# A change to a kernel

A Trainium2 kernel in raw Bass. Each change is traced through the code before it is run; then its result is given, and at the end why.

## The inputs

From the reference program:

~~~python
kernel_name = 'mk_vit_tower_d1_tok_img768_r4_a7be16'
~~~

The reference program's inputs, by name, type and shape:

~~~text
x: float32 [64, 3, 224, 224]
L0_tok_ln1_g: float32 [768]
L0_tok_ln1_b: float32 [768]
L0_tok_W: float32 [768, 192]
L0_tok_b: float32 [192]
L0_tok_ln2_g: float32 [192]
L0_tok_ln2_b: float32 [192]
L0_attn_w_qkv: float32 [576, 192]
L0_attn_b_qkv: float32 [576]
L0_attn_w_proj: float32 [192, 192]
L0_attn_b_proj: float32 [192]
L0_ffn_ln1_g: float32 [192]
L0_ffn_ln1_b: float32 [192]
L0_ffn_in_w: float32 [576, 192]
L0_ffn_in_b: float32 [576]
L0_ffn_out_w: float32 [192, 192]
L0_ffn_out_b: float32 [192]
L0_ffn_mlp_w1: float32 [192, 768]
L0_ffn_mlp_b1: float32 [768]
L0_ffn_mlp_w2: float32 [768, 192]
L0_ffn_mlp_b2: float32 [192]
L0_ffn_ln2_g: float32 [192]
L0_ffn_ln2_b: float32 [192]
L0_ffn_gate_w: float32 [4, 192]
L0_ffn_gate_b: float32 [4]
L0_ffn_exp_w1: float32 [4, 192, 768]
L0_ffn_exp_b1: float32 [4, 768]
L0_ffn_exp_w2: float32 [4, 768, 192]
L0_ffn_exp_b2: float32 [4, 192]
~~~

## The kernel

This version passes the check below. Parts that the changes do not touch are left out, as marked.

~~~python
import itertools
from contextlib import ExitStack
import concourse.bass as bass
from concourse import mybir
ALU = mybir.AluOpType
ACT = mybir.ActivationFunctionType
AX = mybir.AxisListType
F32 = mybir.dt.float32
F16 = mybir.dt.float16
EPS = 1e-5
WSCALE = 16.0
RSQRT_OPS = 2
COUNT_NAMES = itertools.count()
def wait(eng, sem, value):
    if not isinstance(value, int) or value > 0:
        eng.wait_ge(sem, value)
# ... lines 17 to 20 left out
def waits(eng, *counts):
    with ExitStack() as ctx:
        known = []
        for sem, value in counts:
            if not isinstance(value, int):
                reg = ctx.enter_context(eng.register(f"count{next(COUNT_NAMES)}"))
                eng.reg_mov(reg, value)
                value = reg
            known.append((sem, value))
        for sem, value in known:
            wait(eng, sem, value)
def attention_phase(nc, name, src, res, dst, w_qkv, b_qkv, w_proj, b_proj, head_major, affine, heads=12, spent=None):
    n_tok, dim = src.shape
# ... lines 34 to 36 left out
    NU = n_tok // unit_t
# ... lines 38 to 58 left out
    with ExitStack() as ctx:
        def sb(label, shape, dt):
            return ctx.enter_context(nc.sbuf_tensor(f"{name}_{label}", shape, dt))
        def ps(label, shape, dt=F32):
            return ctx.enter_context(nc.psum_tensor(f"{name}_{label}", shape, dt))
        def sem(label):
            return ctx.enter_context(nc.semaphore(f"{name}_{label}"))
# ... lines 66 to 79 left out
        gcol = sb("gcol", [128, 2], F32)
        bcol = sb("bcol", [128, 2], F32)
# ... lines 82 to 117 left out
        w_in = sem("w_in")
# ... lines 119 to 127 left out
        xn_s = sem("xn_s")
# ... lines 129 to 146 left out
        st_s = sem("st_s")
# ... lines 148 to 158 left out
        out_s = sem("out_s")
        OUTS, NORM, REC = 4, 5, 64
        LAG = {"W": 5, "X": 4, "L": 3, "P": 2, "M": 1, "C": 0, "O": -1, "Y": -2, "Z": -3}
        USES = {
# ... lines 163 to 166 left out
        def last_reader(use, step):
            order = [u for u in USES if BANK[u] == BANK[use]]
            for back in range(1, 4 * len(order)):
                at = order.index(use) - back
                _, kind, s, per_unit, this = USES[order[at % len(order)]]
# ... lines 172 to 175 left out
        def steps(eng, body):
            def kinds(s):
                return {k for k, lag in LAG.items() if 0 <= s + lag < NU}
            first, last = 5, NU - 6
            pairs_n = max(0, (last - first + 1) // 2)
            for s in range(-5, min(first, NU + 3)):
                body(s, s % 2, kinds(s))
            stop = first + 2 * pairs_n
            if pairs_n > 0:
                with eng.Fori(0, pairs_n) as i:
                    body(2 * i + first, first % 2, set(LAG))
                    body(2 * i + first + 1, (first + 1) % 2, set(LAG))
            for s in range(stop, NU + 3):
                body(s, s % 2, kinds(s))
# ... lines 190 to 199 left out
        def _(sp):
# ... lines 201 to 209 left out
            else:
                sp.dma_start(wraw[:, :, 0:dim], w_rows).then_inc(w_in, 16)
                sp.dma_start(wraw[:, :, dim:256], w_rows[:, :, 128:dim]).then_inc(w_in, 16)
                sp.dma_start(bq[:], b_qkv[0:4 * rows_q].rearrange("(m p) -> p m", p=rows_q),
                             allow_slow_non_contiguous=True).then_inc(w_in, 16)
# ... lines 215 to 229 left out
            def step(s, par, kinds):
# ... lines 231 to 241 left out
                if "O" in kinds:
                    u, b = s - 1, (par + 1) % 2
                    waits(sp,
# ... lines 245 to 247 left out
                if "L" in kinds and twice:
                    u = s + 3
                    wait(sp, xx_s, 4 * (u + 1))
                    sp.dma_start(r_rows[:, bass.ds(u * 4, 4), :], xx[:]).then_inc(res_s, 16)
                if "C" in kinds:
                    place_maxima(s, par, 1)
                if "W" in kinds:
                    u, b = s + 5, (par + 1) % 2
                    waits(sp,
                          (xn_s, NORM * (u - 1)),
                          (stat_s, 4 * (u - 1) + 1),
                          *(((xx_s, 4 * (u - 1)),) if twice else ()))
                    sp.dma_start(xin[b][:], g_rows[:, bass.ds(u * 4, 4), :]).then_inc(x_in, 16)
                if "P" in kinds:
                    load_stacks(s + 2, par, 0, 0)
                if "O" in kinds:
                    u = s - 1
                    waits(sp,
# ... lines 266 to 270 left out
                if "O" in kinds:
                    u = s - 1
                    waits(sp,
# ... lines 274 to 282 left out
                if "O" in kinds:
                    u, b = s - 1, (par + 1) % 2
                    waits(sp,
                          (xo_s, OUTS * (u - 1) + 1),
                          *(((res_s, 16 * (u + 1)),) if twice else ()))
                    sp.dma_start(xres[b][:], r_rows[:, bass.ds(u * 4, 4), :]).then_inc(xres_s, 16)
            def store_parts(u, b, which):
                waits(sp,
                      (ql_s, 4 * u + 2 * which + 2),
                      *((stk_s[which][a], 32 * (u - 1)) for a in range(2)))
                for slot, t in enumerate((qkh, qkl, qkh) if which else (qkh, qkh, qkl)):
                    sp.dma_start(qk_scr[b, which, slot].rearrange("(m p) t -> p m t", p=rows_q),
                                 t[:, 2 * which:2 * which + 2, :]).then_inc(scr_s[which], 16)
            def load_stacks(u, b, a, which):
                cols = slice(a * tok, (a + 1) * tok)
                waits(sp,
                      (st_s, SLOTS * (u - 2) + (a + 1) * pairs),
                      (scr_s[which], 48 * (u + 1)),
                      (stk_s[which][a], 32 * u))
                rows = qk_scr[b, which, :, :, cols].rearrange("s (d p j) t -> j (s d) p t", j=2, d=hd)
                for j in range(2):
                    dest = (kst if which else qst)[b][64 * j:64 * j + STACK, :, a, 0:tok]
                    sp.dma_start(dest, rows[j]).then_inc(stk_s[which][a], 16)
            def place_maxima(u, b, a):
                waits(sp,
# ... lines 308 to 312 left out
            steps(sp, step)
            sp.wait_ge(out_s, 16 * NU)
# ... lines 315 to 317 left out
        def _(pool):
# ... lines 319 to 330 left out
            def step(s, par, kinds):
                if "X" in kinds:
                    u = s + 4
                    at, var = SCALE_OPS * u, mv[:, :, 1]
                    scale, shift = scales[par], shifts[par]
                    wait(pool, mv_s, 4 * (u + 1))
                    pool.tensor_tensor(scale[:, 0, :], var, eps[:], ALU.add).then_inc(scale_s, 1)
                    pool.wait_ge(scale_s, at + 1)
                    n = 1
                    if twice:
                        pool.tensor_tensor(scale[:, 1, :], scale[:, 0, :], eps[:], ALU.mult).then_inc(scale_s, 1)
                        pool.wait_ge(scale_s, at + 2)
                        pool.tensor_tensor(scale[:, 1, :], scale[:, 1, :], var, ALU.add).then_inc(scale_s, 1)
                        pool.wait_ge(scale_s, at + 3)
                        n = 2
                    pool.tensor_tensor(scale[:, 0:n, :], scale[:, 0:n, :],
                                       minus_half[:, 0:4 * n].rearrange("p (n t) -> p n t", n=n), ALU.pow).then_inc(scale_s, 1)
                    pool.wait_ge(scale_s, at + SCALE_OPS - 2)
                    for i in range(n):
                        ins = pool.tensor_tensor(shift[:, i, :], scale[:, i, :], mv[:, :, 0], ALU.mult)
                    ins.then_inc(scale_s, 1)
                    pool.wait_ge(scale_s, at + SCALE_OPS - 1)
                    pool.tensor_tensor(shift[:, 0:n, :], shift[:, 0:n, :],
                                       minus_one[:, 0:4 * n].rearrange("p (n t) -> p n t", n=n), ALU.mult).then_inc(scale_s, 1)
                    wait(pool, xt_s, 2 * u)
                    if twice:
                        wait(pool, res_s, 16 * u)
                    pool.wait_ge(scale_s, at + SCALE_OPS)
                    pool.tensor_tensor(settled[:], eps[:], eps[:], ALU.add)
                    for t in range(4):
                        pool.tensor_scalar(xn[:, t, 0:dim], xin[par][:, t, :], scale[:, n - 1, t:t + 1], shift[:, n - 1, t:t + 1],
                                           ALU.mult, ALU.add).then_inc(xn_s, 1)
                    pool.wait_ge(xn_s, NORM * u + 4)
                    pool.tensor_tensor(xn[:, :, dim:256], xn[:, :, 128:dim],
                                       ones[0:half_t, 0:tail].unsqueeze(1).to_broadcast([half_t, 4, tail]), ALU.mult).then_inc(xn_s, 1)
                    if twice:
                        for t in range(4):
                            pool.tensor_scalar(xx[:, t, :], xin[par][:, t, :], scale[:, 0, t:t + 1], shift[:, 0, t:t + 1],
                                               ALU.mult, ALU.add).then_inc(xx_s, 1)
                if "O" in kinds:
                    u, b = s - 1, (par + 1) % 2
                    wait(pool, pr_s, OUTS * (u - 1))
                    wait(pool, rec_s, REC * (u + 1))
                    for g in range(3):
                        pool.tensor_tensor(cn[b][:, g, :], ctxs[b][:, g, :], rec[:, g, :], ALU.mult).then_inc(cn_s, 1)
            steps(pool, step)
# ... lines 377 to 379 left out
        def _(act):
            act.wait_ge(w_in, 16 * n_w_loads)
# ... lines 382 to 384 left out
            else:
                act.wait_ge(consts, 9)
                for part in range(2):
                    act.mul(bspread[:, part, :], ones[:], bcol[:, part:part + 1]).then_inc(w_f, 1)
# ... lines 389 to 394 left out
            if affine is not None:
                act.wait_ge(w_f, 6)
                for part in range(2):
                    act.mul(wg[:, part, :], wf[:, part, :], gcol[:, part:part + 1]).then_inc(w_f, 1)
            def step(s, par, kinds):
                for k in range(SLOTS):
                    if k in (0, 2) and "O" in kinds:
                        context(s - 1, (par + 1) % 2, 4 + k // 2)
                    if "L" in kinds:
                        u, b = s + 3, (par + 1) % 2
                        if k in (4, 6):
                            high_part(u, b, k // 2 - 2)
                        if k in (9, 11):
                            high_rows(u, (k - 9) // 2)
                    if k in (4, 6, 8, 10) and "C" in kinds:
                        context(s, par, k // 2 - 2)
                    if k in (5, 7) and "P" in kinds:
                        high_rows(s + 2, (k - 1) // 2)
                    if "C" in kinds:
                        wait(act, pv_s, GROUPS * s + (k - PT) // 2 + 1)
                        wait(act, st_s, SLOTS * s + k + 1)
                        act.activation(pt[k % PT][:].rearrange("p j a t -> p j (a t)"), st_ps[0:half_t, :, 0:unit_t],
                                       ACT.Exp, scale=sm_scale).then_inc(exp_s, 1)
                    if k == 2 and "C" in kinds:
                        maxima_row(s, 1)
                    if k == 8 and "M" in kinds:
                        maxima_row(s + 1, 0)
            def high_rows(u, m):
                wait(act, scr_s[m // 2], 48 * u)
                wait(act, qk_s, 4 * u + m + 1)
                act.activation(qkh[:, m, :], misc[BANK[f"QK{m}"]][0:rows_q, 0:unit_t], ACT.Identity,
# ... lines 426 to 439 left out
            steps(act, step)
        @block.vector
        def _(dve):
# ... lines 443 to 458 left out
            if affine is not None:
                dve.wait_ge(b_ps, 1)
                dve.scalar_tensor_tensor(out=bq16[:], in0=bq[:], scalar=WSCALE, in1=misc[0][0:rows_q, 0:4],
                                         op0=ALU.mult, op1=ALU.add).then_inc(w_ok, 1)
                dve.wait_ge(b_ps, 2)
                dve.scalar_tensor_tensor(out=bv16[:].rearrange("p h d -> p (h d)"), in0=bv[:], scalar=WSCALE,
                                         in1=misc[1][0:half_t, 0:dim], op0=ALU.mult, op1=ALU.add).then_inc(w_ok, 1)
            def step(s, par, kinds):
                for k in range(SLOTS):
                    if k == 0 and "C" in kinds:
                        maxima(s, SLOTS - 1)
                    if k > 0 and "M" in kinds:
                        maxima(s + 1, k - 1)
                    if k == 0 and "C" in kinds:
                        negated_maxima(s, 1)
                    if k == 6 and "M" in kinds:
                        negated_maxima(s + 1, 0)
                    if k == 6 and "O" in kinds:
                        u = s - 1
                        wait(dve, is_s, 16 * u)
                        wait(dve, sum_s, 16 * (u + 1))
                        dve.reciprocal(inv[:], sums[:]).then_inc(inv_s, 1)
                    if k in (1, 4) and "M" in kinds:
                        values(s + 1, (par + 1) % 2, k // 4)
                    if k in (5, 7) and "P" in kinds:
                        low_rows(s + 2, (k - 1) // 2)
                    if "L" in kinds:
                        if k in (9, 11):
                            low_rows(s + 3, (k - 9) // 2)
                        if k in (3, 5):
                            low_part(s + 3, (par + 1) % 2, (k - 3) // 2)
                    if k in (2, 7, 9, 11) and "Y" in kinds:
                        out_rows(s - 2, par, {2: 0, 7: 1, 9: 2, 11: 3}[k])
                    if k == 10 and "W" in kinds:
                        statistics(s + 5, (par + 1) % 2, 0)
                    if "X" in kinds:
                        u = s + 4
                        if k == 0:
                            statistics(u, par, 2)
                        if k == 2:
                            wait(dve, scale_s, SCALE_OPS * u)
                            wait(dve, stat_s, 4 * (u + 1))
                            dve.memset(spacer[:], 0.0)
                            for t in range(4):
                                dve.bn_aggr(mv[:, t, :], stats[:, t, :]).then_inc(mv_s, 1)
# ... lines 504 to 511 left out
            def negated_maxima(u, a):
                wait(dve, mx_s, SLOTS * u + pairs * (a + 1))
                wait(dve, mt_s, 2 * u + a - 1)
                dve.tensor_scalar(negm[:, a], mx[:, a], -1.0 / MROW, None, ALU.mult).then_inc(nm_s, 1)
            def statistics(u, b, first):
                if first == 0:
                    wait(dve, mv_s, 4 * u)
                    wait(dve, x_in, 16 * (u + 1))
                for t in (first, first + 1):
                    dve.bn_stats(stats[:, t, :], xin[b][:, t, :]).then_inc(stat_s, 1)
            def low_part(u, b, part):
# ... lines 523 to 527 left out
                else:
                    dve.scalar_tensor_tensor(out=xl[b][:, 1, 0:unit_t], in0=xh[b][:, 1, 0:unit_t], scalar=lo_mask[:, 0:1],
                                             in1=turned, op0=ALU.mult, op1=ALU.add).then_inc(xl_s, 1)
            def low_rows(u, m):
                wait(dve, scr_s[m // 2], 48 * u)
                wait(dve, qh_s, 4 * u + m + 1)
                dve.scalar_tensor_tensor(out=qkl[:, m, :], in0=misc[BANK[f"QK{m}"]][0:rows_q, 0:unit_t],
                                         scalar=bq16[:, m:m + 1], in1=qkh[:, m, :],
                                         op0=ALU.add, op1=ALU.subtract).then_inc(ql_s, 1)
            def values(u, b, n):
# ... lines 538 to 541 left out
                for x in range(2):
                    ins = dve.tensor_tensor(vp[b][:, 2 * n + x, :, 0:hd], v[:, x], bv16[:], ALU.add)
                ins.then_inc(vp_s, 1)
            def out_rows(u, b, x):
                if x == 0:
                    wait(dve, out_s, 16 * (u - 1))
                    wait(dve, xres_s, 16 * (u + 1))
                wait(dve, pr_s, OUTS * u + x + 1)
                dve.scalar_tensor_tensor(out=xo[b][:, x, :], in0=pr_ps[0:half_t, 0:dim], scalar=1.0 / WSCALE,
                                         in1=xres[b][:, x, :], op0=ALU.mult, op1=ALU.add).then_inc(xo_s, 1)
            steps(dve, step)
        @block.tensor
        def _(pe):
            pe.wait_ge(consts, 9)
            pe.wait_ge(w_in, 16 * n_w_loads)
# ... lines 557 to 571 left out
            if affine is not None:
                for m in range(4):
                    cs = slice(m * rows_q, (m + 1) * rows_q)
                    pe.matmul(misc[0][0:rows_q, m:m + 1], wf[:, 0, cs], bcol[:, 0:1], start=True, stop=False)
                    ins = pe.matmul(misc[0][0:rows_q, m:m + 1], wf[0:tail, 1, cs], bcol[0:tail, 1:2], start=False, stop=True)
# ... lines 577 to 581 left out
            def step(s, par, kinds):
                def take(use):
                    last = last_reader(use, s)
                    if last is not None:
                        wait(pe, *last)
                    return misc[BANK[use]]
                for k in range(SLOTS):
                    if k in (0, 2) and "O" in kinds:
                        weighted_sums(s - 1, (par + 1) % 2, 4 + k // 2)
                    if k in (4, 6, 8, 10) and "C" in kinds:
                        weighted_sums(s, par, k // 2 - 2, 2 * s + 2 if k == 4 else 2 * s + 3 if k == 10 and "M" in kinds else None)
                    if k in (1, 3) and "M" in kinds:
                        values(take(f"V{k // 2}"), s + 1, (par + 1) % 2, k // 2)
                    if k in (5, 7) and "P" in kinds:
                        rows(take(f"QK{k // 2}"), s + 2, par, k // 2)
                    if k in (9, 11) and "L" in kinds:
                        rows(take(f"QK{k // 2 - 4}"), s + 3, (par + 1) % 2, k // 2 - 4)
                    if "C" in kinds:
                        scores(s, par, k)
                    if k == 0 and "C" in kinds:
                        turned_scores(s, par, SLOTS - 1)
                    if k > 0 and "M" in kinds:
                        turned_scores(s + 1, (par + 1) % 2, k - 1)
                    if k in (3, 5) and "L" in kinds:
                        turn_rows(take(f"T{k // 2 - 1}"), s + 3, k // 2 - 1)
                    if "Y" in kinds:
                        for g in {1: (0,), 2: (1, 2), 4: (0, 1), 5: (2,), 8: (0, 1), 9: (2,), 10: (0, 1), 11: (2,)}.get(k, ()):
                            project(s - 2, par, (0, 0, 0, 0, 1, 1, 1, 1, 2, 2, 3, 3)[k], g)
                    if k == 2 and "C" in kinds:
                        turn_maxima(s, 1)
                    if k == 8 and "M" in kinds:
                        turn_maxima(s + 1, 0)
            def scores(u, b, k):
# ... lines 615 to 624 left out
                ins.then_inc(st_s, 1)
# ... lines 626 to 638 left out
            def weighted_sums(u, b, g6, row=None):
                a, first = g6 // 3, 4 * g6
# ... lines 641 to 646 left out
                for kt in range(2):
                    for h4 in range(4):
                        h = (first + h4) % heads
                        ins = pe.matmul(pv_ps[32 * h4:32 * h4 + 32, 0:tok], vp[b][:, 2 * a + kt, h, :], pt[(first + h4) // 2 % PT][:, h4 % 2, kt, :],
                                        start=(kt == 0), stop=(kt == 1), tile_position=(0, 32 * h4))
                ins.then_inc(pv_s, 1)
            def rows(bank, u, b, m):
# ... lines 654 to 667 left out
            def turn_rows(bank, u, part):
                if part == 0:
                    wait(pe, xn_s, NORM * u + 4)
                else:
                    wait(pe, xn_s, NORM * (u + 1))
# ... lines 673 to 691 left out
                                start=(g == 0), stop=(g == 2))
                if g == 2:
                    ins.then_inc(pr_s, 1)
            steps(pe, step)
def products(pe, out, terms):
    for i, (lhs, rhs) in enumerate(terms):
        ins = pe.matmul(out, lhs, rhs, start=(i == 0), stop=(i == len(terms) - 1))
    return ins
def tokenize_phase(nc, img, dst, ln1_g, ln1_b, w, bias, ln2_g, ln2_b):
# ... lines 701 to 709 stand in the diff
    UPG = cols // 2
    NU = n_groups * UPG
    half = feats // 2
    assert n_img % G_IMG == 0 and KT % 2 == 0
    with ExitStack() as ctx:
        def sb(label, shape, dt):
            return ctx.enter_context(nc.sbuf_tensor(f"t_{label}", shape, dt))
        def ps(label, shape, dt=F32):
            return ctx.enter_context(nc.psum_tensor(f"t_{label}", shape, dt))
        def sem(label):
            return ctx.enter_context(nc.semaphore(f"t_{label}"))
        ident = sb("ident", [128, 128], F32)
        ones = sb("ones", [128, R], F32)
        wraw = sb("wraw", [128, KT, dim], F32)
        wf = sb("wf", [128, KT, dim], F32)
        wh = sb("wh", [128, KT, dim], F16)
        wl = sb("wl", [128, KT, dim], F16)
        gcol = sb("gcol", [128, KT], F32)
        bcol = sb("bcol", [128, KT], F32)
        g16 = sb("g16", [128, KT], F32)
        bspread = sb("bspread", [128, KT, R], F32)
# ... lines 731 to 736 left out
        g2 = sb("g2", [R, dim], F32)
        b2 = sb("b2", [R, dim], F32)
        rows = [sb(f"rows{i}", [R, chans, line], F32) for i in range(2)]
# ... lines 740 to 744 left out
        minus_half = sb("minus_half", [R, 2], F32)
        xn = [sb(f"xn{i}", [R, feats], F32) for i in range(2)]
        xh = [[sb(f"xh{i}{t}", [128, KT, R], F16) for t in range(2)] for i in range(2)]
        xl = [[sb(f"xl{i}{t}", [128, KT, R], F16) for t in range(2)] for i in range(2)]
        stats2 = sb("stats2", [R, 2, 6], F32)
        mv2 = [sb(f"mv2_{i}", [R, 2, 2], F32) for i in range(2)]
        spacer = sb("spacer", [R, 1], F32)
        minus_one = sb("minus_one", [R, 2], F32)
# ... lines 753 to 759 stand in the diff
        rows_in = sem("rows_in")
# ... lines 761 to 788 stand in the diff
            w_view = w.rearrange("(q c) e -> c q e", c=chans)
            per = feats // chans // 128
# ... lines 791 to 825 stand in the diff
            pool.memset(ones[:], 1.0).then_inc(consts, 1)
            pool.memset(eps[:], EPS).then_inc(consts, 1)
            pool.memset(minus_half[:], -0.5).then_inc(consts, 1)
            pool.memset(minus_one[:], -1.0).then_inc(consts, 1)
            pool.memset(eps2[:], EPS * WSCALE * WSCALE).then_inc(consts, 1)
            pool.memset(first_two[:], 0.0).then_inc(consts, 1)
            pool.memset(row_mask[:], 0.0).then_inc(consts, 1)
            pool.wait_ge(consts, 8)
            pool.memset(first_two[0:2, :], 1.0).then_inc(consts, 1)
            pool.wait_ge(consts, 9)
            pool.affine_select(out=row_mask[:], in_=row_mask[:], compare_op=ALU.not_equal, fill=-1.0, base=-1,
# ... lines 837 to 845 stand in the diff
                    wait(pool, rsqrt_s, RSQRT_OPS * (u + 1))
# ... lines 847 to 860 stand in the diff
                    wait(pool, rsqrt2_s, RSQRT_OPS * (u + 1))
# ... lines 862 to 881 stand in the diff
                        act.activation(xn[t][:].rearrange("r (a x) -> r a x", x=patch), patches(rows[gb], 2 * v + t), ACT.Identity,
                                       scale=rstd[b][:, t:t + 1], bias=shift[b][:, t:t + 1]).then_inc(xn_s, 1)
                    for t in range(2):
                        wait(act, tr_s, 2 * u + t + 1)
# ... lines 886 to 899 stand in the diff
            dve.tensor_copy(wh[:], wf[:]).then_inc(w_ok, 1)
            dve.wait_ge(w_ok, 2 + 2 * KT)
            dve.tensor_tensor(wl[:], wf[:], wh[:], ALU.subtract).then_inc(w_ok, 1)
            dve.wait_ge(bp_s, 1)
            dve.tensor_tensor(brow[:], yp[0][0:R, 0:dim], bias_row[:], ALU.add).then_inc(bp_s, 1)
            dve.wait_ge(bp_s, 2)
            dve.tensor_scalar(brow[:], brow[:], WSCALE, None, ALU.mult).then_inc(bp_s, 1)
            dve.wait_ge(bp_s, 3)
            dve.tensor_copy(brow_hi[:], brow[:]).then_inc(bp_s, 1)
            dve.wait_ge(bp_s, 4)
# ... lines 910 to 941 stand in the diff
                        dve.bn_stats(stats2[:, t, :], yp[b][0:R, t * dim:(t + 1) * dim]).then_inc(st2_s, 1)
                    wait(dve, st2_s, 2 * (u + 1))
# ... lines 944 to 950 stand in the diff
            for k in range(KT):
                ins = pe.matmul(yp[0][0:R, 0:dim], bspread[:, k, :], wraw[:, k, :], start=(k == 0), stop=(k == KT - 1))
            ins.then_inc(bp_s, 1)
# ... lines 954 to 960 stand in the diff
                        wait(pe, xn_s, 2 * u + t + 1)
                        wait(pe, xl_s, 2 * (u - 1) + t + 1)
                        for k in range(KT):
                            a, kk = divmod(k, KT // 2)
# ... lines 965 to 971 stand in the diff
                            wait(pe, yn_s, 2 * (u - 1))
                        ins = products(pe, yp[b][0:R, t * dim:(t + 1) * dim],
# ... lines 974 to 980 stand in the diff
    n_exp = experts[0].shape[0]
    NF = n_exp + 1
    P = 128
    T = 2 * P
    NU = n_tok // T
    CH = hid // P
    tail = dim - P
    MLP = n_exp
# ... lines 989 to 991 left out
    NT = 2 * NU + SPARE
# ... lines 993 to 1001 left out
    batch_of = [b for b in range(NB) for _ in range(sizes[b])]
# ... lines 1003 to 1009 left out
    with ExitStack() as ctx:
        def sb(label, shape, dt):
            return ctx.enter_context(nc.sbuf_tensor(f"f_{label}", shape, dt))
        def sem(label):
            return ctx.enter_context(nc.semaphore(f"f_{label}"))
# ... lines 1015 to 1018 left out
        before = sb("before", [P, P], F16)
# ... lines 1020 to 1031 left out
        gb = sb("gb", [P, n_exp], F32)
        below = sb("below", [P, n_exp, n_exp], F32)
        above = sb("above", [P, n_exp, n_exp], F32)
        gcol = sb("gcol", [P, 2], F32)
        bcol = sb("bcol", [P, 2], F32)
# ... lines 1037 to 1101 left out
        bank = [ctx.enter_context(nc.psum_tensor(f"f_bank{i}", [P, 512], F32)) for i in range(8)]
# ... lines 1103 to 1105 left out
        w_in = [sem(f"w_in{i}") for i in range(2)]
# ... lines 1107 to 1123 left out
        out_s = sem("out_s")
        st_s = sem("st_s")
        mv_s = sem("mv_s")
        rsqrt_s = sem("rsqrt_s")
        xn_s = sem("xn_s")
# ... lines 1129 to 1172 left out
        def _(sp):
            def load_weights(n):
# ... lines 1175 to 1177 left out
                sp.dma_start(w1f[n % 2][:, 0, :], w1s[f][0:P]).then_inc(w_in[n % 2], 16)
                for part in range(2):
                    sp.dma_start(w1f[n % 2][part * tail:(part + 1) * tail, 1, :], w1s[f][P:dim]).then_inc(w_in[n % 2], 16)
                sp.dma_start(w2f[n % 2][:], w2s[f].rearrange("(c p) e -> p c e", p=P)).then_inc(w_in[n % 2], 16)
# ... lines 1182 to 1191 left out
            for f in range(NF):
                sp.dma_start(b1c[:, f, :], b1s[f].rearrange("(c p) -> p c", p=P), allow_slow_non_contiguous=True).then_inc(small_in, 16)
                sp.dma_start(b2f[0:2, f, :], b2s[f].partition_broadcast(2)).then_inc(small_in, 16)
            sp.dma_start(graw[:], gate_w).then_inc(small_in, 16)
            sp.dma_start(gb[:], gate_b.partition_broadcast(P)).then_inc(small_in, 16)
            for col, vec in ((gcol, ln_g), (bcol, ln_b)):
                v = vec.rearrange("(p o) -> p o", o=1)
                sp.dma_start(col[:, 0:1], v[0:P]).then_inc(small_in, 16)
                for part in range(2):
                    sp.dma_start(col[part * tail:(part + 1) * tail, 1:2], v[P:dim]).then_inc(small_in, 16)
# ... lines 1202 to 1207 left out
            def store(u):
                wait(sp, acc_s, u + 1)
                wait(sp, out_s, 16 * u)
                sp.dma_start(o_rows[:, 2 * u:2 * u + 2, :], acc[u % 3][:]).then_inc(out_s, 16)
# ... lines 1212 to 1220 left out
            for e in range(n_exp):
                at = sp.value_load(pad_at[0:1, e:e + 1], min_val=0, max_val=n_exp * CAP - T)
                sp.dma_start(listed[bass.ds(at, T), :].rearrange("(t p) d -> p t d", p=P), padrows[:, e]).then_inc(pad_s, 16)
# ... lines 1224 to 1228 left out
            for i in range(NT):
# ... lines 1230 to 1232 left out
                sp.dma_start(xg[i % 3][:], listed[bass.ds(at, T), :].rearrange("(t p) d -> p t d", p=P)).then_inc(xg_s[i % 3], 16)
# ... lines 1234 to 1236 left out
        def _(pool):
# ... lines 1238 to 1271 left out
            def scatter(u):
                b = batch_of[u]
                wait(pool, idx_s, b + 1)
                for t in range(2):
                    for c in range(2):
                        j = 2 * t + c
                        wait(pool, sc_s[j], 16 * u)
                        pool.indirect_dma_start(listed, bass.IndirectOffsetOnAxis(ap=idx[b % 2][:, 2 * (u - first_unit[b]) + t, c:c + 1], axis=0),
                                                xr[:, 2 * (u % RING) + t, :], None).then_inc(sc_s[j], 16)
            done = 0
            for s in range(NU + 6):
                if 2 <= s < NU + 2:
# ... lines 1284 to 1286 left out
                    wait(pool, out_s, 16 * (u - 2))
                    pool.tensor_tensor(acc[u % 3][:], x4[u % 3][:], hres[u % 4][:], ALU.add).then_inc(acc_s, 1)
                    wait(pool, mv_s, 2 * (u + 1))
                    wait(pool, xn_s, XN * u)
# ... lines 1291 to 1297 left out
            pool.wait_ge(out_s, 16 * NU)
            for i in range(NT):
# ... lines 1300 to 1303 left out
                for t in range(2):
                    pool.indirect_dma_start(out, bass.IndirectOffsetOnAxis(ap=idg[i % 3][:, t:t + 1], axis=0), yo[i % 3][:, t, :], None,
                                            compute_op=ALU.add).then_inc(add_s[t], 16)
        @block.scalar
        def _(act):
# ... lines 1309 to 1313 left out
            def high_parts(n):
                f = LAYERS[n]
                act.wait_ge(w_in[n % 2], 16 * W_DMAS * (n // 2 + 1))
# ... lines 1317 to 1322 left out
            def hidden(u, pair):
# ... lines 1324 to 1328 left out
                for c in (2 * pair, 2 * pair + 1):
                    src = p1[q % 2][:, (c % 2) * T:(c % 2) * T + T]
                    act.activation(hh[u % 2][:, c, :], src, ACT.Gelu, bias=b1c[:, MLP, c:c + 1], scale=1.0 / WSCALE).then_inc(hh_s, 1)
                    act.activation(hf[pair][:, c % 2, :], src, ACT.Gelu, bias=b1c[:, MLP, c:c + 1], scale=1.0 / WSCALE).then_inc(hf_s, 1)
            def affine_tokens(u):
                wait(act, tm_s, u + 1)
                wait(act, pg_s, u)
                for part in range(2):
                    act.activation(xf[:, part, :], tm[:, part * T:(part + 1) * T], ACT.Identity,
                                   scale=gcol[:, part:part + 1], bias=bcol[:, part:part + 1]).then_inc(xf_s, 1)
# ... lines 1339 to 1359 left out
            def affine_rows(i):
                wait(act, tg_s, i + 1)
                wait(act, el_s, 2 * i)
                for part in range(2):
                    act.activation(xf[:, part, :], tg[i % 2][:, part * T:(part + 1) * T], ACT.Identity,
                                   scale=gcol[:, part:part + 1], bias=bcol[:, part:part + 1]).then_inc(ef_s, 1)
            def expert_hidden(i, pair, e):
# ... lines 1367 to 1369 left out
                for c in (2 * pair, 2 * pair + 1):
                    act.activation(hf[pair][:, c % 2, :], p1[q % 2][:, (c % 2) * T:(c % 2) * T + T], ACT.Gelu,
                                   bias=b1c[:, bass.ds(e, 1), c], scale=1.0 / WSCALE).then_inc(ehf_s, 1)
# ... lines 1373 to 1384 left out
        def _(dve):
# ... lines 1386 to 1392 left out
            dve.scalar_tensor_tensor(out=b2r[:], in0=b2h[:], scalar=row_mask[:, 0:1], in1=b2f[:],
                                     op0=ALU.mult, op1=ALU.add).then_inc(g_f, 1)
            dve.tensor_copy(id_col[:], ids[:, 0:4]).then_inc(g_f, 1)
            def low_parts(n):
                f = LAYERS[n]
                for j, (wf, wh, wl) in enumerate(((w1f[n % 2], w1h, w1l), (w2f[n % 2], w2h, w2l))):
                    dve.wait_ge(w_hi, 2 * n + j + 1)
                    dve.scalar_tensor_tensor(out=wl[:, f], in0=wf[:], scalar=WSCALE, in1=wh[:, f],
                                             op0=ALU.mult, op1=ALU.subtract).then_inc(w_lo, 1)
            def low_tokens(u):
# ... lines 1403 to 1405 left out
                dve.scalar_tensor_tensor(out=ml[u % 2][:, 1, :], in0=mh[u % 2][:, 1, :], scalar=lo_mask[:, 0:1], in1=tx[:, T:2 * T],
                                         op0=ALU.mult, op1=ALU.add).then_inc(ml_s, 1)
# ... lines 1408 to 1414 left out
            def residual(u):
                wait(dve, p2_s, 2 * (u + 1))
                wait(dve, acc_s, u - 2)
                wait(dve, xn_s, XN * (u - 2))
                wait(dve, x_in[u % 4], 48 * (u // 4 + 1))
                dve.scalar_tensor_tensor(out=x4[u % 3][:], in0=p2[u % 2][:, 0:2 * dim].rearrange("p (t d) -> p t d", t=2),
                                         scalar=1.0 / WSCALE, in1=xin[u % 4][:, :, 0:dim],
                                         op0=ALU.mult, op1=ALU.add).then_inc(x4_s, 1)
                dve.wait_ge(x4_s, u + 1)
                for t in range(2):
                    dve.bn_stats(stats[:, t, :], x4[u % 3][:, t, :]).then_inc(st_s, 1)
                wait(dve, rsqrt_s, RSQRT_OPS * u)
                dve.wait_ge(st_s, 2 * (u + 1))
# ... lines 1428 to 1430 left out
            def normed(u):
# ... lines 1432 to 1435 left out
                for t in range(2):
                    dve.tensor_scalar(xr[:, at + t, 0:dim], x4[u % 3][:, t, :], mv[:, t, 0:1], rstd[:, t:t + 1],
                                      ALU.subtract, ALU.mult).then_inc(xn_s, 1)
# ... lines 1439 to 1446 left out
            def choose(b):
                m, at = 2 * sizes[b], PRE * b
                four = [P, m, n_exp, n_exp]
                rows = lg[:, 0:m].unsqueeze(3).to_broadcast(four)
                cols = lg[:, 0:m].unsqueeze(2).to_broadcast(four)
# ... lines 1452 to 1545 left out
            steps = [P, n_exp, NT]
# ... lines 1547 to 1628 left out
        def _(pe):
# ... lines 1630 to 1654 left out
            def second_product(u, c):
                t, first = c // 3, 2 * (c % 3)
# ... lines 1657 to 1742 left out
            def expert_second(i, c, e):
                t, first = c // 3, 2 * (c % 3)
# ... lines 1745 to 1774 left out
    n_tok, dim = out.shape[0] * out.shape[1], out.shape[2]
    def scratch(label):
        return nc.dram_tensor(label, (n_tok, dim), F32, kind="Internal").ap()
# ... lines 1778 to 1810 left out
~~~

## The check

Each version is built for the chip and then run in the instruction-level simulator with its race detector on. The run must end, and the outputs must be finite and agree with the reference within bounds. A version can fail by a data race, a semaphore race, a deadlock, NaN or inf, wrong values, a read of memory that it has not written, or a refusal by the build. The simulator fills memory that was never written with NaN and refuses most reads of bytes that still belong to an earlier tile. The race detector takes semaphore waits and drains, with what follows from them, as order. Queue order serves between TensorE's matmuls and transposes, except in the row-tile case below; on another engine it does not order a compute instruction's write after an earlier compute instruction's read, whatever the distance. It also counts as data races, when nothing orders them, two engines on one PSUM bank and 32-partition quadrant, reads included; two matmuls from different row tiles of one tiling mode into one bank and quadrant; and two Pool instructions in which different Q7 cores both read or both write the same 16 partitions, the cores being counted from each operand's start partition. A wait on an engine's compute instruction covers its earlier compute instructions. Most reads of SBUF or PSUM bytes last written under another tensor's name are refused, padding included.

## Change 1, to the kernel above

~~~diff
--- before.py
+++ after.py
@@ -701,9 +701,13 @@
     n_img, chans, side, _ = img.shape
     patch = 16
     cols = side // patch
-    G_IMG = 8
-    R = G_IMG * cols
-    n_groups = n_img // G_IMG
+    G_IMG = 16
+    G_ROWS = cols // 2
+    R = G_IMG * G_ROWS
+    n_groups = 2 * n_img // G_IMG
+    PARTS = 4
+    N_LOADS = chans * PARTS
+    YN = 4
     feats, dim = w.shape
     KT = feats // 128
     line = patch * side
@@ -753,7 +757,7 @@
         rstd2 = [sb(f"rstd2_{i}", [R, 2], F32) for i in range(2)]
         shift2 = [sb(f"shift2_{i}", [R, 2], F32) for i in range(2)]
         eps2 = sb("eps2", [R, 2], F32)
-        yn = [sb(f"yn{i}", [R, 2, dim], F32) for i in range(2)]
+        yn = [sb(f"yn{i}", [R, 2, dim], F32) for i in range(YN)]
         turned = [ps(f"turned{i}", [128, 2, 512]) for i in range(2)]
         yp = [ps(f"yp{i}", [128, 512]) for i in range(2)]
         consts, w_in, w_ok, bp_s = sem("consts"), sem("w_in"), sem("w_ok"), sem("bp_s")
@@ -761,28 +765,21 @@
         st_s, mv_s, rsqrt_s, sh_s = sem("st_s"), sem("mv_s"), sem("rsqrt_s"), sem("sh_s")
         xn_s, tr_s, xh_s, xl_s = sem("xn_s"), sem("tr_s"), sem("xh_s"), sem("xl_s")
         yp_s, sh2_s, st2_s, mv2_s, rsqrt2_s, yn_s = (sem("yp_s"), sem("sh2_s"), sem("st2_s"), sem("mv2_s"), sem("rsqrt2_s"), sem("yn_s"))
-        aff, out_s = sem("aff"), sem("out_s")
+        aff, out_s = sem("aff"), [sem(f"out_s{i}") for i in range(YN)]
         LAG = {"A": 2, "B": 1, "C": 0, "D": -1}
-        BODY = 2 * UPG
-        def steps(eng, body):
-            def kinds(s):
-                return {k for k, lag in LAG.items() if 0 <= s + lag < NU}
-            first = 3
-            n = (NU - 2 - first) // BODY
-            for s in range(-2, first):
-                body(s, s, 0, kinds(s))
-            if n > 0:
-                with eng.Fori(0, n) as i:
-                    for c in range(first, first + BODY):
-                        body(BODY * i + c, c, i, set(LAG))
-            for s in range(first + BODY * max(n, 0), NU + 1):
-                body(s, s, 0, kinds(s))
-        def group(c, i, lag):
-            g, v = divmod(c + lag, UPG)
-            return 2 * i + g, g % 2, v
+        def steps(body):
+            for s in range(-2, NU + 1):
+                body(s, {k for k, lag in LAG.items() if 0 <= s + lag < NU})
         def patches(buf, col):
             return buf[:].rearrange("r c (l x) -> r (c l) x", l=patch)[:, :, col * patch:(col + 1) * patch]
-        out_rows = dst.rearrange("(r x) d -> r x d", x=cols)
+        out_rows = dst.rearrange("(i h x) d -> i h x d", h=cols, x=cols)
+        lines = patch // PARTS
+        def load(eng, g, which):
+            c, part = divmod(which, PARTS)
+            src = img[g // 2 * G_IMG:(g // 2 + 1) * G_IMG, c].rearrange("i (h l) x -> i h l x", l=patch)
+            src = src[:, g % 2 * G_ROWS:(g % 2 + 1) * G_ROWS, part * lines:(part + 1) * lines].rearrange("i h l x -> i h (l x)")
+            to = rows[g % 2][:, c, part * lines * side:(part + 1) * lines * side]
+            eng.dma_start(to, src).then_inc(rows_in, 16)
         block = ctx.enter_context(nc.Block())
         @block.sync
         def _(sp):
@@ -791,35 +788,32 @@
             for k in range(KT):
                 c, q = divmod(k, per)
                 sp.dma_start(wraw[:, k, :], w_view[c, q * 128:(q + 1) * 128, :]).then_inc(w_in, 16)
-                for col, vec in ((gcol, ln1_g), (bcol, ln1_b)):
-                    v = vec.rearrange("(q c) -> c q", c=chans)[c, q * 128:(q + 1) * 128].rearrange("(p o) -> p o", o=1)
-                    sp.dma_start(col[:, k:k + 1], v, allow_slow_non_contiguous=True).then_inc(w_in, 16)
+            for col, vec in ((gcol, ln1_g), (bcol, ln1_b)):
+                for c in range(chans):
+                    v = vec.rearrange("(q p c) -> c p q", c=chans, p=128)[c]
+                    sp.dma_start(col[:, c * per:(c + 1) * per], v, allow_slow_non_contiguous=True).then_inc(w_in, 16)
             for t, vec in ((bias_row, bias), (g2, ln2_g), (b2, ln2_b)):
                 sp.dma_start(t[:], vec.partition_broadcast(R)).then_inc(w_in, 16)
-            def load(g, b, images):
-                for j in images:
-                    src = img[bass.ds(g * G_IMG + j, 1)].rearrange("o c (h l) x -> (o h) c (l x)", l=patch)
-                    sp.dma_start(rows[b][j * cols:(j + 1) * cols], src).then_inc(rows_in, 16)
-            def step(s, c, i, kinds):
+            def step(s, kinds):
+                if "D" in kinds:
+                    u = s - 1
+                    g, v = divmod(u, UPG)
+                    wait(sp, aff, 2 * (u + 1))
+                    to = out_rows[g // 2 * G_IMG:(g // 2 + 1) * G_IMG, g % 2 * G_ROWS:(g % 2 + 1) * G_ROWS, 2 * v:2 * v + 2]
+                    sp.dma_start(to.rearrange("i h x d -> i h (x d)"),
+                                 yn[u % YN][:].rearrange("r x d -> r (x d)")).then_inc(out_s[u % YN], 16)
                 if "B" in kinds:
-                    g, gb, v = group(c, i, 1)
-                    if v < G_IMG // 2 and not (isinstance(g, int) and g + 1 >= n_groups):
+                    u = s + 1
+                    g, v = divmod(u, UPG)
+                    if v < 4 and g + 1 < n_groups:
                         if v == 0:
-                            waits(sp,
-                                  (xn_s, 2 * (s + 1)),
-                                  (st_s, 4 * (s + 1) + 1))
-                        else:
-                            wait(sp, xn_s, 2 * (s + 1))
-                        load(g + 1, 1 - gb, (2 * v, 2 * v + 1))
-                if "D" in kinds:
-                    g, gb, v = group(c, i, -1)
-                    waits(sp,
-                          (aff, 2 * (s - 1) + 2),
-                          (out_s, 16 * (s - 1)))
-                    sp.dma_start(out_rows[bass.ds(g * R, R), 2 * v:2 * v + 2, :], yn[(c - 1) % 2][:]).then_inc(out_s, 16)
-            load(0, 0, range(G_IMG))
-            steps(sp, step)
-            sp.wait_ge(out_s, 16 * NU)
+                            wait(sp, xn_s, 2 * u)
+                            wait(sp, st_s, 4 * u)
+                        for which in range(v * N_LOADS // 4, (v + 1) * N_LOADS // 4):
+                            load(sp, g + 1, which)
+            steps(step)
+            for i in range(YN):
+                sp.wait_ge(out_s[i], 16 * ((NU - i + YN - 1) // YN))
         @block.gpsimd
         def _(pool):
             pool.memset(ident[:], 0.0).then_inc(consts, 1)
@@ -837,9 +831,9 @@
                                pattern=[[0, 1]], channel_multiplier=1).then_inc(consts, 1)
             pool.affine_select(out=ident[:], in_=ident[:], compare_op=ALU.not_equal, fill=1.0, base=0,
                                pattern=[[-1, 128]], channel_multiplier=1).then_inc(consts, 1)
-            def step(s, c, i, kinds):
+            def step(s, kinds):
                 if "A" in kinds:
-                    u, b = s + 2, c % 2
+                    u, b = s + 2, s % 2
                     wait(pool, mv_s, 2 * (u + 1))
                     wait(pool, xn_s, 2 * (u - 1))
                     rsqrt(pool, rsqrt_s, u * RSQRT_OPS, mv[b][:, :, 1], rstd[b][:], eps[:], minus_half[:])
@@ -847,14 +841,8 @@
                     pool.tensor_tensor(shift[b][:], mv[b][:, :, 0], rstd[b][:], ALU.mult).then_inc(sh_s, 1)
                     wait(pool, sh_s, 2 * u + 1)
                     pool.tensor_tensor(shift[b][:], shift[b][:], minus_one[:], ALU.mult).then_inc(sh_s, 1)
-                if "D" in kinds:
-                    u, b = s - 1, (c - 1) % 2
-                    wait(pool, yn_s, 2 * (u + 1))
-                    pool.tensor_tensor(yn[b][:], yn[b][:], g2[:].unsqueeze(1).to_broadcast([R, 2, dim]), ALU.mult).then_inc(aff, 1)
-                    wait(pool, aff, 2 * u + 1)
-                    pool.tensor_tensor(yn[b][:], yn[b][:], b2[:].unsqueeze(1).to_broadcast([R, 2, dim]), ALU.add).then_inc(aff, 1)
                 if "C" in kinds:
-                    u, b = s, c % 2
+                    u, b = s, s % 2
                     wait(pool, mv2_s, 2 * (u + 1))
                     wait(pool, yn_s, 2 * (u - 1))
                     rsqrt(pool, rsqrt2_s, u * RSQRT_OPS, mv2[b][:, :, 1], rstd2[b][:], eps2[:], minus_half[:])
@@ -862,20 +850,29 @@
                     pool.tensor_tensor(shift2[b][:], mv2[b][:, :, 0], rstd2[b][:], ALU.mult).then_inc(sh2_s, 1)
                     wait(pool, sh2_s, 2 * u + 1)
                     pool.tensor_tensor(shift2[b][:], shift2[b][:], minus_one[:], ALU.mult).then_inc(sh2_s, 1)
-            steps(pool, step)
+                if "D" in kinds:
+                    u, b = s - 1, (s - 1) % YN
+                    wait(pool, yn_s, 2 * (u + 1))
+                    pool.tensor_tensor(yn[b][:], yn[b][:], g2[:].unsqueeze(1).to_broadcast([R, 2, dim]), ALU.mult).then_inc(aff, 1)
+                    wait(pool, aff, 2 * u + 1)
+                    pool.tensor_tensor(yn[b][:], yn[b][:], b2[:].unsqueeze(1).to_broadcast([R, 2, dim]), ALU.add).then_inc(aff, 1)
+            steps(step)
         @block.scalar
         def _(act):
-            act.wait_ge(w_in, 16 * (3 * KT + 3))
+            for which in range(N_LOADS):
+                load(act, 0, which)
+            act.wait_ge(w_in, 16 * (KT + 2 * chans + 3))
             act.mul(g16[:], gcol[:], WSCALE).then_inc(w_ok, 1)
             act.wait_ge(w_ok, 1)
             act.wait_ge(consts, 2)
             for k in range(KT):
                 act.mul(wf[:, k, :], wraw[:, k, :], g16[:, k:k + 1]).then_inc(w_ok, 1)
                 act.mul(bspread[:, k, :], ones[:], bcol[:, k:k + 1]).then_inc(w_ok, 1)
-            def step(s, c, i, kinds):
+            def step(s, kinds):
                 if "B" in kinds:
-                    u, b = s + 1, (c + 1) % 2
-                    _, gb, v = group(c, i, 1)
+                    u, b = s + 1, (s + 1) % 2
+                    g, v = divmod(u, UPG)
+                    gb = g % 2
                     for t in range(2):
                         wait(act, sh_s, 2 * (u + 1))
                         wait(act, tr_s, 2 * (u - 1) + t + 1)
@@ -886,14 +883,14 @@
                         wait(act, yp_s, u - 1)
                         act.copy(xh[b][t][:].rearrange("p (a k) r -> p a (k r)", a=2), turned[t][:, :, 0:KT // 2 * R]).then_inc(xh_s, 1)
                 if "D" in kinds:
-                    normalise(s - 1, (c - 1) % 2)
+                    normalise(s - 1, (s - 1) % 2)
             def normalise(u, b):
                 wait(act, sh2_s, 2 * (u + 1))
-                wait(act, out_s, 16 * (u - 1))
+                wait(act, out_s[u % YN], 16 * (u // YN))
                 for t in range(2):
-                    act.activation(yn[b][:, t, :], yp[b][0:R, t * dim:(t + 1) * dim], ACT.Identity,
+                    act.activation(yn[u % YN][:, t, :], yp[b][0:R, t * dim:(t + 1) * dim], ACT.Identity,
                                    scale=rstd2[b][:, t:t + 1], bias=shift2[b][:, t:t + 1]).then_inc(yn_s, 1)
-            steps(act, step)
+            steps(step)
         @block.vector
         def _(dve):
             dve.wait_ge(w_ok, 1 + 2 * KT)
@@ -910,32 +907,33 @@
             dve.wait_ge(consts, 11)
             dve.scalar_tensor_tensor(out=brow_parts[:], in0=brow_hi[:], scalar=row_mask[:, 0:1], in1=brow[:],
                                      op0=ALU.mult, op1=ALU.add).then_inc(bp_s, 1)
-            def step(s, c, i, kinds):
+            def step(s, kinds):
                 if "A" in kinds:
-                    u, b = s + 2, c % 2
-                    g, gb, v = group(c, i, 2)
-                    wait(dve, rows_in, 16 * G_IMG * (g + 1))
+                    u, b = s + 2, s % 2
+                    g, v = divmod(u, UPG)
+                    gb = g % 2
+                    wait(dve, rows_in, 16 * N_LOADS * (g + 1))
                     wait(dve, mv_s, 2 * u)
                     for t in range(2):
                         for h in range(2):
                             x = patches(rows[gb], 2 * v + t)[:, h * (half // patch):(h + 1) * (half // patch), :]
                             dve.bn_stats(stats[:, t, h, :], x).then_inc(st_s, 1)
                 if "A" in kinds:
-                    u, b = s + 2, c % 2
+                    u, b = s + 2, s % 2
                     wait(dve, sh_s, 2 * (u - 1))
                     wait(dve, st_s, 4 * (u + 1))
                     dve.memset(spacer[:], 0.0)
                     for t in range(2):
                         dve.bn_aggr(mv[b][:, t, :], stats[:, t]).then_inc(mv_s, 1)
                 if "B" in kinds:
-                    u, b = s + 1, (c + 1) % 2
+                    u, b = s + 1, (s + 1) % 2
                     for t in range(2):
                         wait(dve, xh_s, 2 * u + t + 1)
                         wait(dve, yp_s, u - 1)
                         dve.tensor_tensor(xl[b][t][:].rearrange("p (a k) r -> p a (k r)", a=2), turned[t][:, :, 0:KT // 2 * R],
                                           xh[b][t][:].rearrange("p (a k) r -> p a (k r)", a=2), ALU.subtract).then_inc(xl_s, 1)
                 if "C" in kinds:
-                    u, b = s, c % 2
+                    u, b = s, s % 2
                     wait(dve, yp_s, u + 1)
                     wait(dve, mv2_s, 2 * u)
                     for t in range(2):
@@ -944,7 +942,7 @@
                     dve.memset(spacer[:], 0.0)
                     for t in range(2):
                         dve.bn_aggr(mv2[b][:, t, :], stats2[:, t, :]).then_inc(mv2_s, 1)
-            steps(dve, step)
+            steps(step)
         @block.tensor
         def _(pe):
             pe.wait_ge(w_ok, 1 + 2 * KT)
@@ -954,7 +952,7 @@
             pe.wait_ge(bp_s, 5)
             pe.wait_ge(consts, 11)
             pe.wait_ge(w_ok, 3 + 2 * KT)
-            def step(s, c, i, kinds):
+            def step(s, kinds):
                 if "B" in kinds:
                     u = s + 1
                     for t in range(2):
@@ -965,7 +963,7 @@
                             ins = pe.transpose(turned[t][:, a, kk * R:(kk + 1) * R], xn[t][:, k * 128:(k + 1) * 128], ident[0:R, 0:R])
                         ins.then_inc(tr_s, 1)
                 if "C" in kinds:
-                    u, b = s, c % 2
+                    u, b = s, s % 2
                     for t in range(2):
                         wait(pe, xl_s, 2 * u + t + 1)
                         if t == 0:
@@ -974,7 +972,7 @@
                                        [(x[b][t][:, k, :], m[:, k, :]) for k in range(KT) for x, m in ((xh, wh), (xh, wl), (xl, wh))]
                                        + [(first_two[:], brow_parts[:])])
                     ins.then_inc(yp_s, 1)
-            steps(pe, step)
+            steps(step)
 def ffn_phase(nc, x3, h1, out, mlp, experts, ln_g, ln_b, gate_w, gate_b):
     n_tok, dim = x3.shape
     hid = mlp[0].shape[1]
~~~

### Trace

1. Hunks in the order of the diff.
 - Constants: `G_IMG` 8 to 16, `G_ROWS = cols // 2`, `R = G_IMG * G_ROWS`, `n_groups`, `PARTS`, `N_LOADS`, `YN`.
 - `yn`: two buffers become four.
 - `out_s`: one semaphore becomes a list of four. The hardware loop becomes a Python loop. `out_rows` takes dimensions i h x d. `load` is new and increments `rows_in`.
 - Sync: `gcol`/`bcol` loads regrouped on `w_in`. Stores move ahead of row loads. The guards on `rows_in` loads change. The end waits are per `out_s[i]`.
 - Pool: "D" moves after "C", with `yn[b]` on `YN`.
 - Scalar: issues the group 0 loads. The `w_in` total changes. `normalise` uses `yn[u % YN]` and `out_s[u % YN]`.
 - Vector: the `rows_in` threshold becomes `16 * N_LOADS * (g + 1)`. Tensor: index changes only.

2. Shapes. The printed lines of the kernel do not fix `side`. With 224 as an example, cols = 14, G_ROWS = 7, and R = 16*7 = 112, the same as 8*14. UPG is 7. `n_groups = 2 * n_img // 16` equals n_img // 8. Group g takes images from `g // 2 * 16` and patch rows from `g % 2 * 7`. Partition i*7+h matches the i h order of both DMA sides. With chans = 3, N_LOADS is 12. `yn` grows by 2 * 2 * dim * 4 bytes, about 3 KiB for dim 192, which is small.

3. DMA operands. `to` is [112, 896] while `src` is [16, 7, 896], and the store pairs [16, 7, 384] with [112, 384]. Element counts and order agree. The SBUF side steps partitions only in dim 0, as the Trainium skill asks of SBUF access patterns. Whether the builder demands equal ranks is not visible, so a small risk of refusal remains.

4. Weights. `vec.rearrange("(q p c) -> c p q", ...)[c]` reads element (q*128+p)*chans+c, which is the old element for k = c*per+q. The DMAs number KT for `wraw`, 2*chans for the columns and 3 for the vectors. `act.wait_ge(w_in, 16 * (KT + 2 * chans + 3))` is the full total, so no partial count is waited on.

5. `yn` slots. Unit u writes `yn[u % 4]` after `out_s[u % YN]` reaches 16*(u//4). For u = 4 this is 16, meaning unit 0's store has landed. For u = 9 the slot is 1 and the threshold 32, meaning units 1 and 5. Can two stores on one slot be in flight? Unit 4's store needs `aff` 10, hence unit 4's `yn_s`, hence the `out_s[0]` wait of 16. They cannot. The end wait for slot i is 16*ceil((NU-i)/4), which is exact.

6. Pool order. Could C(s) before D(s-1) close a cycle? C(s) needs `mv2_s` 2(s+1), thus `yp_s` s+1, thus PE C(s), which waits for `yn_s` 2(s-1), unit s-2. ACT gives that in step s-1 from `sh2_s` of Pool step s-2. D(s-1) needs `yn_s` 2s from ACT step s. That needs `sh2_s` 2s and `sh_s` 2(s+2), both from Pool step s-1. No cycle appears.

7. Reuse of `rows`. At the start of group g (u = 7g, v = 0), sync loads group g+1 into the buffer of group g-1. `wait(sp, xn_s, 2 * u)` covers ACT's reads through unit 7g-1. `wait(sp, st_s, 4 * u)` covers the `bn_stats` reads of the same units. The bytes being overwritten are free.

8. Count on `rows_in`. The old guard was `(st_s, 4 * (s + 1) + 1)`. The +1 demanded a statistic of unit u, which belongs to group g, so DVE had already passed its `rows_in` wait for group g before any load of g+1 started. The new guard is `4 * u` and no longer says that. Does something else supply it? In a middle trip, s = 6, u = 7, g = 1, sync first waits in "D" for `aff` 2*(5+1) = 12. Pool reaches that `aff` after its "A" of step 6, which waits for `mv_s` 2*(8+1) = 18. That covers unit 8, whose statistics follow the `rows_in` wait for group 1. The `aff` wait restores the order there, and this suspicion closes for middle trips.

9. First trips. At s = -2, `kinds` gives only "A" and sync does nothing. At s = -1, "B" is present with u = 0, g = 0, v = 0, while "D" would need s-1 >= 0 and is absent. `wait(sp, xn_s, 0)` and `wait(sp, st_s, 0)` pass through `wait`, which emits nothing for an integer value of 0. Sync then issues `load(sp, 1, which)` for which = 0, 1, 2. At s = 0, u = 1 and v = 1. "D" is still absent and v is not 0, so which = 3, 4, 5 go out unguarded too. The first sync wait before a row load is `aff` 2 at s = 1. Six group 1 loads can therefore add up to 96 to `rows_in` with no dependence on group 0.

10. The waiter. ACT issues the twelve group 0 loads, each +16, making 192. DVE at s = -2 does `wait(dve, rows_in, 16 * N_LOADS * (g + 1))` = 192 for unit 0. Both sets increment the one semaphore, and up to 288 can arrive. Eight group 0 loads plus four group 1 loads also make 192.
 - Could something hold sync's loads back? Its preceding instructions are weight `dma_start`s, with no wait among those printed.
 - Could something hold DVE until group 0 has landed? Its earlier waits are on `w_ok`, `bp_s` and `consts`. ACT's `w_in` wait covers weights only, and nothing waits on `rows_in` in between.
 - Does queue order help? The loads sit on the ACT and SP queues. The Trainium skill says that issuing engines share the same 16 DMA engines, that completion is not FIFO, and that two in-flight DMAs sharing a semaphore can let a wait pass early. Only two or more groups are needed, which the two-buffer design implies.
 The suspicion stands: different increments can meet the wait for 192.

11. Consequence for data. `dve.bn_stats` on `rows[0]` then has no sure order after ACT's DMA writes. The root, met first at the wait itself, is the ambiguous count. A data-race label is the nearest alternative.

12. Remaining places. `xn`, `xh`, `xl`, `yp` and `turned` keep their waits, and only indices change (s % 2 equals the old c % 2 in effect). `spacer` and `stats` are unchanged.

13. Ranking. The certain structural fault is the unguarded group 1 loads at s = -1 and s = 0, which share `rows_in` with group 0's wait at 192. The rank mismatch of the DMA operands is a lesser build risk. The forecast is a semaphore race on `rows_in` at the first statistics wait.

Verdict before the run: it fails with a semaphore race (chance of passing: 9 in 100).

### Result

The version failed with a semaphore race.

~~~text
SemaphoreRace: DVE (I-2459) waits for semaphore $105 t_rows_in >= 192, which can be met by Activation (I-1529) (incremented it to 16), Activation (I-1530) (incremented it to 32), Activation (I-1531) (incremented it to 48), Activation (I-1532) (incremented it to 64), Activation (I-1533) (incremented it to 80), Activation (I-1534) (incremented it to 96), Activation (I-1535) (incremented it to 112), Activation (I-1536) (incremented it to 128), Activation (I-1537) (incremented it to 144), Activation (I-1538) (incremented it to 160), Activation (I-1539) (incremented it to 176), Activation (I-1540) (incremented it to 192) and also by Activation (I-1535) (incremented it to 112), Activation (I-1536) (incremented it to 128), Activation (I-1537) (incremented it to 144), Activation (I-1538) (incremented it to 160), Activation (I-1539) (incremented it to 176), Activation (I-1540) (incremented it to 
~~~

## Trying a fix

Steps 9 and 10 found this: DVE I-2459 waits for t_rows_in >= 192, which Activation I-1529 to I-1540 meet. The alternative set starts at I-1535 and is cut off, likely before sync's early group 1 loads. The lost +1 must return on the `st_s` guard.

~~~diff
--- before.py
+++ after.py
@@ -809,5 +809,5 @@
                         if v == 0:
                             wait(sp, xn_s, 2 * u)
-                            wait(sp, st_s, 4 * u)
+                            wait(sp, st_s, 4 * u + 1)
                         for which in range(v * N_LOADS // 4, (v + 1) * N_LOADS // 4):
                             load(sp, g + 1, which)
~~~

For group 0 the guard becomes `st_s` 1, which DVE raises only after its wait for 192. Every group 1 load then follows that wait; later groups get the same order. Unit u's statistics are issued in the step before sync asks for them, and its rows were requested in the previous group, so no cycle appears. Space and totals stay the same. The main remaining risk is a second fault hidden behind this early one, in stores or reordered Pool work. Chance of passing: 88 in 100.

The patched version passed the check.

The run confirms that one more count on `st_s` before each group's first load removes the semaphore race; a chip run was not made. The patch cures the fault. It gives up the start of the group 1 loads while group 0's are in flight. The forecast's "its rows were requested in the previous group" is false for unit 0: Activation requests group 0 before any unit. The run did not test the guard's later trips alone; there the `aff` wait already gives the order.

## Why change 1 failed

The message brings out the deciding rule: a wait may not be met by increments that it was not meant to count. An extra increment is safe when ordered after the wait, or after the increments that the wait counted.

Before the change `(st_s, 4 * (s + 1) + 1)` was 1 at s = -1, which held the group 1 loads until DVE had passed its wait.

The Trainium skill's DMA page reports stale reads on trn2 when in-flight DMAs share a semaphore, so a chip could compute statistics on unlanded rows (not run).

The trace in hindsight. The forecast of the trace was right. Steps 9 and 10 decided it: six unguarded group 1 loads, 96 extra counts, against DVE's wait for 192; recounted, both hold. Step 8 correctly found that the old `+1` had been the protection and that for middle trips the `aff` wait replaces it. The result settles the wait and the 192. The second set in the message is cut off, but it starts six loads later, at I-1535, and the 96 counts so left out are what sync's six early loads add. The patched version keeps the DMA operands of step 3, so that doubt about ranks is closed. Step 2 took `side` as 224 and `chans` as 3 as examples; the message's twelve Activation increments up to 192 fit N_LOADS of 12. Step 10's claim about sync's earlier instructions can be checked in full: the listing and the diff together print every line of sync's body in this phase, and no wait stands before the step function.

To carry over. When loads of several groups increment one DMA semaphore, from one issuing engine or from two, check that each later load is held until the earlier count's waiter has passed or the loads it counts have landed, and evaluate the guards at the first trip, where a value of 0 emits no wait.
